# A change to a kernel

A Trainium2 kernel in raw Bass. Each change is traced through the code before it is run; then its result is given, and at the end why.

## The inputs

The reference program's inputs, by name, type and shape:

~~~text
x: float32 [16, 256, 256]
ctx_1024: float32 [16, 120, 256]
mask_BxSxS2_ik1: int32 [16, 256, 120]
L0_xattn_Wq: float32 [256, 256]
L0_xattn_Wkv: float32 [256, 512]
L0_ffn_W1: float32 [8, 256, 1024]
L0_ffn_b1: float32 [8, 1024]
L0_ffn_W2: float32 [8, 1024, 256]
L0_ffn_b2: float32 [8, 256]
L0_ffn_gate_W: float32 [256, 8]
L0_ffn_shared_W: float32 [256, 256]
L0_ffn_shared_b: float32 [256]
L0_ffn_gamma: float32 [256]
L0_ffn_beta: float32 [256]
L1_xattn_Wq: float32 [256, 256]
L1_xattn_Wk: float32 [256, 256]
L1_xattn_Wv: float32 [256, 256]
L1_ffn_weight: float32 [256, 256]
L1_ffn_bias: float32 [256]
~~~

## The kernel

This version passes the check below. Parts that the changes do not touch are left out, as marked.

~~~python
from collections import namedtuple
from contextlib import ExitStack
import numpy as np
import concourse.bass as bass
from concourse import mybir
from concourse.bass import IndirectOffsetOnAxis
F32 = mybir.dt.float32
BF16 = mybir.dt.bfloat16
I32 = mybir.dt.int32
U32 = mybir.dt.uint32
ALU = mybir.AluOpType
ACT = mybir.ActivationFunctionType
AX = mybir.AxisListType
P = 128
B, S, D = 16, 256, 256
TOK = B * S
TILES = TOK // P
# ... lines 18 to 21 left out
E, HID = 8, 1024
# ... lines 23 to 42 left out
def ge(eng, sem, value):
    if isinstance(value, int) and value <= 0:
        return
    eng.wait_ge(sem, value)
# ... lines 47 to 53 left out
def build(nc, x, ctx, mask, wq0, wkv0, w1, b1, w2, b2, gate_w, shared_w, shared_b, gamma, beta,
# ... lines 55 to 62 left out
    with outer:
# ... lines 64 to 80 left out
        attention = attention_phase(nc, sem, past, ident, shared, logits, w1_sb, s_w1, w1, w2_sb, s_w2, w2,
                        x, ctx, wq0, wkv0, gate_w, shared_w, shared_b, beta, x2_d, xn2_d)
# ... lines 83 to 93 left out
        second = dict(
            wv=late("c_wv", [P, KC, D]), wkq=late("c_wkq", [P, KC, D]),
            wdT=late("c_wdT", [P, KC, D]), gam=late("c_gamma", [P, D]), fb=late("c_fb", [P, D]),
            bound=late("c_bound", [P, B, 2, CTX]), half=late("c_minus_half", [P, 2]),
# ... lines 98 to 136 left out
def attention_phase(nc, sem, past, ident, shared, logits, w1_sb, s_w1, w1, w2_sb, s_w2, w2,
                    x, ctx, wq0, wkv0, gate_w, shared_w, shared_b, beta, x2_d, xn2_d):
    st = ExitStack()
    with st:
# ... lines 141 to 144 left out
        SG = D + E
        RG = 4
        PAIR = 2 * CTX
        wq = sb("a_wq", [P, KC, D])
        wkv = sb("a_wkv", [P, KC, 2 * D])
        wsg = sb("a_wsg", [P, KC, SG])
        sb_bc = sb("a_shared_b", [P, D])
        bet = sb("a_beta", [P, D])
# ... lines 153 to 157 left out
        xn = xin
        xnT = sb("a_xnT", [P, KC, S])
        ctx_t = sb("a_ctx", [P, D])
        ctxT = sb("a_ctxT", [P, KC, CTX])
        qT = sb("a_qT", [P, KC, S])
        kT = sb("a_kT", [P, KC, CTX])
        kbd = sb("a_kbd", [P, KC, 2, CTX])
        vaug = [sb(f"a_vaug{i}", [P, H, VB]) for i in range(2)]
        mx = [sb(f"a_max{h}", [P, 8]) for h in range(2)]
        pr = [sb(f"a_probs{h}", [P, 8, CTX]) for h in range(2)]
        pT = [sb(f"a_probsT{h}", [P, 4, P]) for h in range(2)]
        oT = sb("a_oT", [P, 4, P])
        rinv = sb("a_rinv", [P, H])
        xres = [sb(f"a_xres{u}", [P, D]) for u in range(2)]
        x2 = [sb(f"a_x2_{u}", [P, D]) for u in range(2)]
        xn2 = [sb(f"a_xn2_{u}", [P, D]) for u in range(2)]
        xn2T = sb("a_xn2T", [P, KC, P])
        bn1 = sb("a_bn1", [P, 2, 6])
        mv1 = sb("a_mv1", [P, 2, 2])
        ve1 = sb("a_var_eps1", [P, 2])
        rstd1 = sb("a_rstd1", [P, 2])
        bn2 = sb("a_bn2", [P, 6])
        mv2 = sb("a_mv2", [P, 2])
        ve2 = sb("a_var_eps2", [P, 1])
        rstd2 = sb("a_rstd2", [P, 1])
        S_ps = ps("a_S", [P, RG, 512])
        T_ps = [ps(f"a_T{h}", [P, 512]) for h in range(2)]
        O_ps = ps("a_O", [P, 512])
        M_ps = ps("a_M", [P, 512])
        ctxT_ps = T_ps[0][:, 0:KC * CTX].rearrange("p (k n) -> p k n", k=KC)
        xnT_ps = T_ps[1][:, :].rearrange("p (k n) -> p k n", k=KC)
        v_ps = T_ps[1][0:CTX, 0:D]
        k_ps = O_ps[:, 0:KC * CTX].rearrange("p (k n) -> p k n", k=KC)
        q_ps = O_ps[:, :].rearrange("p (k n) -> p k n", k=KC)
        s_wq, s_wkv, s_wsg, s_sbb = (sem(f"a_{n}_loaded") for n in ("wq", "wkv", "wsg", "sb"))
        s_bet = sem("a_beta_loaded")
        s_const = sem("a_constants")
        s_vinit = sem("a_vaug_set")
        s_xin = sem("a_xin_loaded")
        s_ctx = sem("a_ctx_loaded")
        s_xres = [sem(f"a_xres{u}_loaded") for u in range(2)]
        s_st1 = sem("a_ln1_stats")
        s_r1 = sem("a_ln1_inverse_std")
        s_xn = sem("a_xn_ready")
        s_xnT_p = sem("a_xnT_psum")
        s_xnT = sem("a_xnT_ready")
        s_ctxT_p = sem("a_ctxT_psum")
        s_ctxT = sem("a_ctxT_ready")
        s_k_p = sem("a_k_psum")
        s_k = sem("a_k_ready")
        s_kbd = sem("a_kbd_ready")
        s_q_p = sem("a_q_psum")
        s_q = sem("a_q_ready")
        s_v_p = sem("a_v_psum")
        s_v = sem("a_v_ready")
        s_S = sem("a_scores")
        s_mx = sem("a_max_ready")
        s_sub = sem("a_scores_less_max")
        s_exp = sem("a_exp_ready")
        s_T_p = sem("a_probsT_psum")
        s_T = sem("a_probsT_ready")
        s_pv = sem("a_pv_psum")
        s_oT = sem("a_oT_ready")
        s_ob = sem("a_attn_psum")
        s_rinv = sem("a_rinv_ready")
        s_att = sem("a_attn_scaled")
        s_x2 = sem("a_x2_ready")
        s_x2b = sem("a_x2_beta_ready")
        s_st2 = sem("a_ln2_stats")
        s_r2 = sem("a_ln2_inverse_std")
        s_xn2 = sem("a_xn2_ready")
        s_x2st = [sem(f"a_x2_{u}_stored") for u in range(2)]
        s_xn2st = [sem(f"a_xn2_{u}_stored") for u in range(2)]
        s_xn2T_p = sem("a_xn2T_psum")
        s_xn2T = sem("a_xn2T_ready")
        s_sg_p = sem("a_shared_gate_psum")
        s_sg = sem("a_shared_gate_read")
        x_b = x.rearrange("b (u p) d -> b p u d", p=P)
        x_t = x.rearrange("b (u p) d -> (b u p) d", p=P)
        def batch(b):
# ... lines 238 to 263 stand in the diff
                rows = E * HID // B
                cols = rows // P * D
                sp.dma_start(w2_sb[:, b * cols:(b + 1) * cols]
# ... lines 267 to 301 stand in the diff
        def gpsimd(pool):
            pool.memset(ident[:], 0.0).then_inc(s_const, 1)
            pool.memset(band[:], 1.0).then_inc(s_const, 1)
            pool.memset(half[:], -0.5).then_inc(s_const, 1)
            for i in range(2):
                pool.memset(vaug[i][:], 0.0).then_inc(s_vinit, 1)
            pool.wait_ge(s_vinit, 2)
            for i in range(2):
                pool.memset(vaug[i][:, :, DH:DH + 1], 1.0).then_inc(s_vinit, 1)
            pool.wait_ge(s_const, 3)
            pool.affine_select(out=ident[:], in_=ident[:], compare_op=ALU.not_equal, fill=1.0,
                               base=0, pattern=[[-1, P]], channel_multiplier=1
                               ).then_inc(s_const, 1)
            pool.affine_select(out=band[:], in_=band[:], compare_op=ALU.is_ge, fill=0.0,
                               base=0, pattern=[[-DH, 8]], channel_multiplier=1
                               ).then_inc(s_const, 1)
            pool.wait_ge(s_const, 5)
            pool.affine_select(out=band[:], in_=band[:], compare_op=ALU.is_ge, fill=0.0,
                               base=DH - 1, pattern=[[DH, 8]], channel_multiplier=-1
                               ).then_inc(s_const, 1)
            pool.wait_ge(s_const, 6)
            pool.tensor_tensor(odd[:], band[:, 0:4], band[:, 4:8], ALU.add
                               ).then_inc(s_const, 1)
            pool.wait_ge(s_const, 7)
            pool.tensor_tensor(hmask[:], odd[:, 0:2], odd[:, 2:4], ALU.add
# ... lines 327 to 353 stand in the diff
                    i = pool.tensor_tensor(
# ... lines 355 to 413 stand in the diff
                ge(pe, s_sub, 2 * t)
                for h in range(2):
                    for r in range(RG):
                        rows = slice(32 * r, 32 * r + 32)
                        i = pe.matmul(S_ps[:, r, h * PAIR:(h + 1) * PAIR],
                                      qT[rows, h, u * P:(u + 1) * P],
                                      kbd[rows, h].rearrange("p j c -> p (j c)"),
# ... lines 421 to 434 stand in the diff
                                  pT[q % 2][0:CTX, j, :],
# ... lines 436 to 529 stand in the diff
                i.then_inc(s_st1, 1)
                dve.wait_ge(s_st1, 2 * b + 1)
                for v in range(2):
# ... lines 533 to 538 stand in the diff
                                          rstd1[:, v:v + 1], ALU.subtract, ALU.mult)
                i.then_inc(s_xn, 1)
            def scores_of(h):
# ... lines 542 to 551 stand in the diff
                    pr[h][:].rearrange("p (r j) c -> p r j c", r=RG), scores_of(h),
# ... lines 553 to 558 stand in the diff
                dve.wait_ge(s_rinv, t + 1)
                ge(dve, s_x2st[t % 2], 16 * (t // 2))
                dve.tensor_tensor(x2[t % 2][:].rearrange("p (h v) -> p h v", v=DH),
                                  heads[:, :, 0:DH],
# ... lines 563 to 689 stand in the diff
def routing_phase(nc, sem, past, b1_rows, b1, b2_bc, b2, s_b12, shared, logits,
                  weights12, gather_idx, slot_idx, scatter_idx, tile_expert, acc_d, w_d):
    st = ExitStack()
    with st:
        def sb(name, shape, dt=F32):
            return st.enter_context(nc.sbuf_tensor(name, shape, dt))
        def ps(name, shape, dt=F32):
            return st.enter_context(nc.psum_tensor(name, shape, dt))
        TE = TILES * E
        NS = SLOT_TILES
        GT = 4
        GC = 2 * GT
        GROUPS = TILES // GT
        ones_b = sb("r_ones", [P, P], BF16)
        before_b = sb("r_before", [P, P], BF16)
        down_i = sb("r_down_i", [P, E], I32)
        down = sb("r_down", [P, E])
        zeros_b = sb("r_zeros", [P, 2 * SLOT_TILES], BF16)
        iota_i = sb("r_iota_i", [P, P], I32)
        iota = sb("r_iota", [P, P], BF16)
        iota_f = sb("r_iota_f", [P, P])
        choice_i = sb("r_choice_i", [P, 2], I32)
        tnum_i = sb("r_tnum_i", [P, TILES], I32)
        mx = sb("r_mx", [P, TILES])
        pb = sb("r_probs", [P, TILES, E])
        sm = sb("r_sum", [P, TILES])
        rest = sb("r_rest", [P, TILES, E])
        oh = [sb(f"r_choice{k}", [P, TILES, E]) for k in range(2)]
        sel = sb("r_sel", [P, TE], BF16)
        best = sb("r_best", [P, TILES])
        tmp = sb("r_tmp", [P, TILES, E])
        pk = sb("r_pk", [P, 2, TILES])
        cum = [sb(f"r_cum{i}", [P, TILES, E]) for i in range(2)]
        nt_i = sb("r_ntiles_i", [P, E], I32)
        nt = [sb(f"r_ntiles{i}", [P, E]) for i in range(5)]
        pos = sb("r_pos", [P, TILES, E])
        posk = sb("r_posk", [P, TILES, 2])
        posk_i = sb("r_posk_i", [P, TILES, 2], I32)
        lo_i = sb("r_lo_i", [P, TILES, 2], I32)
        hi_i = sb("r_hi_i", [P, TILES, 2], I32)
        lo = sb("r_lo", [P, TILES * 2], BF16)
        hi = sb("r_hi", [P, TILES * 2], BF16)
        choice = sb("r_choice", [P, 2])
        tnum_b = sb("r_tnum_b", [P, TILES, 2], BF16)
        oh_lo = [sb(f"r_oh_lo{k}", [P, GC, P], BF16) for k in range(2)]
        is_hi = [sb(f"r_is_hi{k}", [P, GC, NS], BF16) for k in range(2)]
        oh_hi = [sb(f"r_oh_hi{k}", [P, GC, 2, NS], BF16) for k in range(2)]
        val = sb("r_val", [P, NS])
        val2 = sb("r_val2", [P, NS])
        dummy = sb("r_dummy_row", [P, NS])
        dummy_i = sb("r_dummy_row_i", [P, NS], I32)
        ends = sb("r_ends", [P, NS, E])
        te = sb("r_te", [P, NS])
        W_ps = ps("r_W", [P, TE])
        C_ps = ps("r_C", [P, TE])
        V_ps = ps("r_V", [P, 2, NS])
        s_c = sem("r_constants")
        s_g = sem("r_shared_gelu")
        s_sh = sem("r_shared_stored")
        s_d = sem("r_vector_step")
        s_shift = sem("r_logits_less_max")
        s_exp = sem("r_exp")
        s_sel = sem("r_selection")
        s_cnt = sem("r_counts")
        s_hl = sem("r_slots_ready")
        s_oh = sem("r_tiles_found")
        s_lo = sem("r_places_found")
        s_cp = sem("r_choice_parts")
        s_tp = sem("r_tile_parts")
        s_v = sem("r_onehots_used")
        s_val = sem("r_values_psum")
        s_wt = sem("r_weights_ready")
        s_wst = sem("r_weights_stored")
        s_tab = sem("r_tables_ready")
        def after_attention(eng):
            for s, value in past["attention"]:
                eng.wait_ge(s, value)
        def gpsimd(pool):
            after_attention(pool)
            pool.memset(ones_b[:], 1.0).then_inc(s_c, 1)
# ... lines 770 to 798 left out
        def vector(dve):
# ... lines 800 to 876 left out
            def one_hots(g, k):
                cols = bass.ds(g * GC, GC)
                if not isinstance(g, int):
                    dve.wait_ge(s_v, g - 1)
# ... lines 881 to 926 left out
        def tensor(pe):
# ... lines 928 to 932 left out
            def add_values(g, k):
# ... lines 934 to 940 left out
                i.then_inc(s_v, 1)
# ... lines 942 to 946 left out
        def sync(sp):
# ... lines 948 to 958 left out
            sp.dma_start(b2_bc[:], b2.rearrange("e d -> (e d)").partition_broadcast(P)
# ... lines 960 to 968 left out
def expert_phase(nc, sem, past, ident, w1_sb, w2_sb, b1_rows, b2_bc, s_w1, s_w2, s_b12,
# ... lines 970 to 972 left out
    with st:
# ... lines 974 to 988 left out
        wq = sb("b_wq", [P, KC, D])
# ... lines 990 to 992 left out
        vq, mg = wq, wk
# ... lines 994 to 1015 left out
        s_q = sem("b_quantise_step")
# ... lines 1017 to 1025 left out
        def sync(sp):
            for s, value in past["tables"]:
                sp.wait_ge(s, value)
            for dst, src in ((wk, wk1), (wq, wq1), (second["wv"], wv1)):
# ... lines 1030 to 1033 left out
            for dst, src in ((second["gam"], gamma), (second["fb"], ffn_b)):
                sp.dma_start(dst[:], src.partition_broadcast(P)).then_inc(second["s_vec"], 16)
# ... lines 1036 to 1075 left out
        def tensor(pe):
# ... lines 1077 to 1136 left out
            def body(n, i, first, last):
                if first:
                    pe.wait_ge(s_w2, 16 * B)
# ... lines 1140 to 1148 left out
                if early(n, 5):
                    pe.wait_ge(s_pre, WKT)
                    turn_weights(wq)
# ... lines 1152 to 1157 left out
        def vector(dve):
# ... lines 1159 to 1179 left out
            def done(ins):
                ins.then_inc(s_q, 1)
                steps[0] += 1
                dve.wait_ge(s_q, steps[0])
# ... lines 1184 to 1212 left out
            dve.wait_ge(s_w1, 16 * B)
# ... lines 1214 to 1218 left out
            def body(n, i, first, last):
# ... lines 1220 to 1225 left out
                for part in range(B // 4):
# ... lines 1227 to 1271 left out
def second_phase(nc, sem, past, ident, second, x2_d, acc_d, ctx, out):
    st = ExitStack()
    with st:
# ... lines 1275 to 1285 left out
        gT, vv = ring("c_gT", [P, KC, CTX], n=B), ring("c_v", [P, D], n=B)
# ... lines 1287 to 1336 left out
        s_xnT_p = sem("c_xnT_psum")
        s_xnT = sem("c_xnT_ready")
        s_ctxT_p = sem("c_ctxT_psum")
        s_ctxT = sem("c_ctxT_ready")
# ... lines 1341 to 1343 left out
        s_v = sem("c_v_ready")
# ... lines 1345 to 1366 left out
        def exists(n):
            return 0 <= n < B
# ... lines 1369 to 1374 left out
        CYCLES = range(-2, B + 2)
# ... lines 1376 to 1378 left out
        def sync(sp):
# ... lines 1380 to 1404 left out
            for n in range(CTX_RING, B):
                load_context(n)
            for c in CYCLES:
# ... lines 1408 to 1413 left out
            for i in range(2):
                sp.wait_ge(s_ost[i], 8 * B)
        def gpsimd(pool):
# ... lines 1417 to 1451 left out
            for c in CYCLES:
# ... lines 1453 to 1463 left out
        def vector(dve):
# ... lines 1465 to 1481 left out
            def residual(n):
                i = n % 2
                dve.wait_ge(NA.s_r, NA.inverse(n))
                dve.wait_ge(s_cen, n + 1)
                dve.wait_ge(s_x2_in[n % RING], loaded(n))
                for u in range(2):
                    j = dve.scalar_tensor_tensor(out=x3[n % RING][:, u, :], in0=cen[i][:, u, :],
                                                 scalar=NA.rstd[i][:, u:u + 1],
                                                 in1=x2[n % RING][:, u, :],
                                                 op0=ALU.mult, op1=ALU.add)
                j.then_inc(s_x3, 1)
# ... lines 1493 to 1527 left out
            for c in CYCLES:
# ... lines 1529 to 1541 left out
                if exists(c + 2):
                    n = c + 2
                    residual(n)
                    dve.wait_ge(s_x3, n + 1)
                    stats(N3, x3[n % RING], n)
        def scalar(act):
# ... lines 1548 to 1554 left out
            def normalise_x3(n):
                ge(act, s_xnT_p, n - 1)
# ... lines 1557 to 1560 left out
            def keep_xnT(n):
                act.wait_ge(s_xnT_p, n + 1)
                ge(act, s_z_p, n - 1)
                act.copy(xnT[n % 2][:], xnT_ps[:]).then_inc(s_xnT, 1)
            def keep_context(n):
                act.wait_ge(s_ctxT_p, n + 1)
                ge(act, s_v_p, n - 1)
                act.copy(ctxT[n % 2][:], ctxT_ps).then_inc(s_ctxT, 1)
            def keep_projected(n):
                if exists(n + 1):
                    keep_context(n + 1)
# ... lines 1572 to 1574 left out
                act.copy(vv[n][0:CTX, :], v_ps).then_inc(s_v, 1)
# ... lines 1576 to 1604 left out
            keep_context(0)
            for n in range(EARLY):
                keep_projected(n)
            for c in CYCLES:
# ... lines 1609 to 1625 left out
        def tensor(pe):
# ... lines 1627 to 1647 left out
            def turn_context(n):
                pe.wait_ge(s_ctx_in[n % CTX_RING], 16 * (n // CTX_RING) + 16)
                ge(pe, s_ctxT, n)
                for k in range(KC):
                    j = pe.transpose(ctxT_ps[:, k, :],
                                     ctx_t[n % CTX_RING][0:CTX, k * P:(k + 1) * P],
                                     ident[0:CTX, 0:CTX])
                j.then_inc(s_ctxT_p, 1)
            def turn_rows(n):
                pe.wait_ge(s_xn3, n + 1)
                ge(pe, s_xnT, n)
# ... lines 1659 to 1662 left out
                j.then_inc(s_xnT_p, 1)
            def project_context(n):
                if exists(n + 1):
                    turn_context(n + 1)
                pe.wait_ge(s_ctxT, n + 1)
# ... lines 1668 to 1673 left out
                ge(pe, s_v, n)
# ... lines 1675 to 1678 left out
            def scores(n):
                pe.wait_ge(s_g, n + 1)
                pe.wait_ge(s_xnT, n + 1)
                ge(pe, s_z, n)
                ge(pe, s_pT, n)
                for u in range(2):
                    for k in range(KC):
                        j = pe.matmul(z_ps[:, u, :], xnT[n % 2][:, k, u * P:(u + 1) * P],
                                      gT[n][:, k, :], start=(k == 0), stop=(k == KC - 1))
                j.then_inc(s_z_p, 1)
            def turn_probs(n):
                pe.wait_ge(s_e, n + 1)
                ge(pe, s_pT, n)
                for u in range(2):
                    j = pe.transpose(pT_ps[:, u, :], pr[n % 2][:, u, :], ident[:])
                j.then_inc(s_pT_p, 1)
            def weigh(n):
                pe.wait_ge(s_pT, n + 1)
                pe.wait_ge(s_v, n + 1)
                ge(pe, s_x4, n)
                for u in range(2):
                    j = pe.matmul(o_ps[:, u, :], pT[n % 2][0:CTX, u, :], vv[n][0:CTX, :],
                                  start=True, stop=True)
                j.then_inc(s_o_p, 1)
            turn_context(0)
# ... lines 1704 to 1707 left out
            for c in CYCLES:
                if exists(c):
                    turn_probs(c)
                    weigh(c)
# ... lines 1712 to 1715 left out
                if exists(c + 1):
                    scores(c + 1)
# ... lines 1718 to 1727 left out
def kernel(**inputs):
# ... lines 1729 to 1740 left out
    return r.results[0]["result"].reshape(B, S, D)
~~~

## The check

Each version is built for the chip and then run in the instruction-level simulator with its race detector on. The run must end, and the outputs must be finite and agree with the reference within bounds. A version can fail by a data race, a semaphore race, a deadlock, NaN or inf, wrong values, a read of memory that it has not written, or a refusal by the build. The simulator fills memory that was never written with NaN and refuses most reads of bytes that still belong to an earlier tile.

## Change 1, to the kernel above

~~~diff
--- before.py
+++ after.py
@@ -238,26 +238,39 @@
             return 0 <= b < B
         def tile(t):
             return 0 <= t < TILES
+        CYCLES = range(-2, B + 2)
         def sync(sp):
             def load_x(b):
+                if not batch(b):
+                    return
                 ge(sp, s_xnT_p, b)
                 sp.dma_start(xin[:], x_b[b]).then_inc(s_xin, 16)
             def load_ctx(b):
+                if not batch(b):
+                    return
                 ge(sp, s_ctxT_p, b)
                 sp.dma_start(ctx_t[0:CTX, :], ctx[b]).then_inc(s_ctx, 16)
             def load_residual(t):
+                if not tile(t):
+                    return
                 ge(sp, s_x2, t - 1)
                 sp.dma_start(xres[t % 2][:], x_t[t * P:(t + 1) * P, :]
                              ).then_inc(s_xres[t % 2], 16)
             def store_x2(t):
+                if not tile(t):
+                    return
                 sp.wait_ge(s_x2b, t + 1)
                 sp.dma_start(x2_d[t * P:(t + 1) * P, :], x2[t % 2][:]
                              ).then_inc(s_x2st[t % 2], 16)
             def store_xn2(t):
+                if not tile(t):
+                    return
                 sp.wait_ge(s_xn2, t + 1)
                 sp.dma_start(xn2_d[t * P:(t + 1) * P, :], xn2[t % 2][:]
                              ).then_inc(s_xn2st[t % 2], 16)
             def load_expert_weights(b):
+                if not batch(b):
+                    return
                 sp.dma_start(w1_sb[:, b * HID:(b + 1) * HID],
                              w1.rearrange("e d h -> (e d) h")[b * P:(b + 1) * P, :]
                              ).then_inc(s_w1, 16)
@@ -267,35 +280,28 @@
                              .rearrange("p (c d) -> p c d", d=D),
                              w2.rearrange("e h d -> (e h) d")[b * rows:(b + 1) * rows, :]
                              .rearrange("(c p) d -> p c d", p=P)).then_inc(s_w2, 16)
-            load_x(0)
-            load_ctx(0)
-            sp.dma_start(wkv[:], wkv0.rearrange("(k p) n -> p k n", p=P)).then_inc(s_wkv, 16)
-            sp.dma_start(wq[:], wq0.rearrange("(k p) n -> p k n", p=P)).then_inc(s_wq, 16)
-            load_x(1)
-            load_ctx(1)
-            load_residual(0)
-            load_residual(1)
-            sp.dma_start(sb_bc[:], shared_b.partition_broadcast(P)).then_inc(s_sbb, 16)
-            sp.dma_start(bet[:], beta.partition_broadcast(P)).then_inc(s_bet, 16)
-            sp.dma_start(wsg[:, :, 0:D], shared_w.rearrange("(k p) n -> p k n", p=P)
-                         ).then_inc(s_wsg, 16)
-            sp.dma_start(wsg[:, :, D:SG], gate_w.rearrange("(k p) n -> p k n", p=P)
-                         ).then_inc(s_wsg, 16)
-            for t in range(TILES):
-                b, u = t // 2, t % 2
-                if u == 0:
-                    load_expert_weights(b)
-                if tile(t - 2):
-                    store_xn2(t - 2)
-                    store_x2(t - 2)
-                if u == 0 and batch(b + 2):
-                    load_x(b + 2)
-                    load_ctx(b + 2)
-                if t >= 1 and tile(t + 1):
-                    load_residual(t + 1)
-            for t in (TILES - 2, TILES - 1):
-                store_xn2(t)
-                store_x2(t)
+            def load_weights():
+                sp.dma_start(wkv[:], wkv0.rearrange("(k p) n -> p k n", p=P)).then_inc(s_wkv, 16)
+                sp.dma_start(wq[:], wq0.rearrange("(k p) n -> p k n", p=P)).then_inc(s_wq, 16)
+                sp.dma_start(sb_bc[:], shared_b.partition_broadcast(P)).then_inc(s_sbb, 16)
+                sp.dma_start(bet[:], beta.partition_broadcast(P)).then_inc(s_bet, 16)
+                sp.dma_start(wsg[:, :, 0:D], shared_w.rearrange("(k p) n -> p k n", p=P)
+                             ).then_inc(s_wsg, 16)
+                sp.dma_start(wsg[:, :, D:SG], gate_w.rearrange("(k p) n -> p k n", p=P)
+                             ).then_inc(s_wsg, 16)
+            for b in CYCLES:
+                t = 2 * b
+                load_x(b + 2)
+                store_xn2(t - 3)
+                store_x2(t - 2)
+                load_ctx(b + 2)
+                if b == CYCLES[0]:
+                    load_weights()
+                load_residual(t + 1)
+                load_expert_weights(b)
+                store_x2(t - 1)
+                store_xn2(t - 2)
+                load_residual(t)
             for u in range(2):
                 sp.wait_ge(s_x2st[u], 16 * B)
                 sp.wait_ge(s_xn2st[u], 16 * B)
@@ -327,27 +333,39 @@
                                ).then_inc(s_const, 1)
             pool.wait_ge(s_const, 8)
             def inverse_std1(b):
+                if not batch(b):
+                    return
                 pool.wait_ge(s_st1, 2 * b + 2)
                 pool.tensor_scalar(ve1[:], mv1[:, :, 1], EPS, None, ALU.add).then_inc(s_r1, 1)
                 pool.wait_ge(s_r1, 2 * b + 1)
                 ge(pool, s_xn, b)
                 pool.tensor_tensor(rstd1[:], ve1[:], half[:], ALU.pow).then_inc(s_r1, 1)
             def inverse_std2(t):
+                if not tile(t):
+                    return
                 pool.wait_ge(s_st2, 2 * t + 2)
                 pool.tensor_scalar(ve2[:], mv2[:, 1:2], EPS, None, ALU.add).then_inc(s_r2, 1)
                 pool.wait_ge(s_r2, 2 * t + 1)
                 ge(pool, s_xn2, t)
                 pool.tensor_tensor(rstd2[:], ve2[:], half[:, 0:1], ALU.pow).then_inc(s_r2, 1)
             def residual(t):
+                if not tile(t):
+                    return
                 pool.wait_ge(s_att, t + 1)
                 pool.wait_ge(s_xres[t % 2], 16 * (t // 2) + 16)
                 pool.tensor_tensor(x2[t % 2][:], x2[t % 2][:], xres[t % 2][:], ALU.add
                                    ).then_inc(s_x2, 1)
             def add_beta(t):
+                if not tile(t):
+                    return
+                if t == 0:
+                    pool.wait_ge(s_bet, 16)
                 pool.wait_ge(s_xn2, t + 1)
                 pool.tensor_tensor(x2[t % 2][:], x2[t % 2][:], bet[:], ALU.add
                                    ).then_inc(s_x2b, 1)
             def key_blocks(b):
+                if not batch(b):
+                    return
                 pool.wait_ge(s_k, b + 1)
                 ge(pool, s_S, 2 * b)
                 for k in range(KC):
@@ -355,59 +373,74 @@
                         kbd[:, k], kT[:, k].unsqueeze(1).broadcast_to([P, 2, CTX]),
                         hmask[:].unsqueeze(2).broadcast_to([P, 2, CTX]), ALU.mult)
                 i.then_inc(s_kbd, 1)
-            inverse_std1(0)
-            key_blocks(0)
-            inverse_std1(1)
-            pool.wait_ge(s_bet, 16)
-            for t in range(TILES):
-                b, u = t // 2, t % 2
-                if tile(t - 2):
-                    add_beta(t - 2)
-                if u == 1 and batch(b + 1):
-                    key_blocks(b + 1)
-                if tile(t - 1):
-                    residual(t - 1)
-                    inverse_std2(t - 1)
-                if u == 1 and batch(b + 2):
-                    inverse_std1(b + 2)
-            add_beta(TILES - 2)
-            residual(TILES - 1)
-            inverse_std2(TILES - 1)
-            add_beta(TILES - 1)
+            for b in CYCLES:
+                t = 2 * b
+                residual(t - 2)
+                inverse_std2(t - 2)
+                residual(t - 1)
+                key_blocks(b + 1)
+                inverse_std2(t - 1)
+                add_beta(t - 2)
+                inverse_std1(b + 2)
+                add_beta(t - 1)
         def tensor(pe):
             def turn_context(b):
+                if not batch(b):
+                    return
                 pe.wait_ge(s_ctx, 16 * b + 16)
+                ge(pe, s_T, 4 * (2 * b - 3) + 3)
                 for k in range(KC):
                     i = pe.transpose(ctxT_ps[:, k, :], ctx_t[0:CTX, k * P:(k + 1) * P],
                                      ident[0:CTX, 0:CTX])
                 i.then_inc(s_ctxT_p, 1)
             def turn_inputs(b):
+                if not batch(b):
+                    return
                 pe.wait_ge(s_xn, b + 1)
+                ge(pe, s_T, 4 * (2 * b - 3) + 4)
                 for k in range(KC):
                     for v in range(2):
                         i = pe.transpose(xnT_ps[:, k, v * P:(v + 1) * P],
                                          xn[:, v, k * P:(k + 1) * P], ident[:])
                 i.then_inc(s_xnT_p, 1)
             def keys(b):
+                if not batch(b):
+                    return
+                if b == 0:
+                    pe.wait_ge(s_wkv, 16)
                 pe.wait_ge(s_ctxT, b + 1)
+                ge(pe, s_oT, 2 * b - 2)
                 for m in range(KC):
                     for k in range(KC):
                         i = pe.matmul(k_ps[:, m, :], wkv[:, k, m * P:(m + 1) * P],
                                       ctxT[:, k, :], start=(k == 0), stop=(k == KC - 1))
                 i.then_inc(s_k_p, 1)
             def queries(b):
+                if not batch(b):
+                    return
+                if b == 0:
+                    pe.wait_ge(s_wq, 16)
                 pe.wait_ge(s_xnT, b + 1)
+                ge(pe, s_oT, 2 * b - 1)
+                pe.wait_ge(s_k, b + 1)
                 for m in range(KC):
                     for k in range(KC):
                         i = pe.matmul(q_ps[:, m, :], wq[:, k, m * P:(m + 1) * P],
                                       xnT[:, k, :], start=(k == 0), stop=(k == KC - 1))
                 i.then_inc(s_q_p, 1)
             def values(b):
+                if not batch(b):
+                    return
+                pe.wait_ge(s_ctxT, b + 1)
+                pe.wait_ge(s_xnT, b + 1)
+                ge(pe, s_T, 4 * (2 * b - 2) + 4)
                 for k in range(KC):
                     i = pe.matmul(v_ps, ctxT[:, k, :], wkv[:, k, D:2 * D],
                                   start=(k == 0), stop=(k == KC - 1))
                 i.then_inc(s_v_p, 1)
             def scores(t):
+                if not tile(t):
+                    return
                 b, u = t // 2, t % 2
                 pe.wait_ge(s_kbd, b + 1)
                 pe.wait_ge(s_q, b + 1)
@@ -421,14 +454,30 @@
                                       start=True, stop=True, skip_group_check=True)
                 i.then_inc(s_S, 1)
             def turn_probs(t, q):
+                if not tile(t):
+                    return
                 pe.wait_ge(s_exp, 2 * t + q // 2 + 1)
                 ge(pe, s_T, 4 * t + q - 1)
+                later = t // 2 + 2 if batch(t // 2 + 1) else 0
+                if (t % 2, q) == (0, 0):
+                    ge(pe, s_ctxT, later)
+                if (t % 2, q) == (0, 1):
+                    ge(pe, s_xnT, later)
+                if (t % 2, q) == (1, 1):
+                    ge(pe, s_v, later)
                 for j in range(4):
                     i = pe.transpose(T_ps[q % 2][0:CTX, j * P:(j + 1) * P],
                                      pr[q // 2][:, 4 * (q % 2) + j, :], ident[:])
                 i.then_inc(s_T_p, 1)
             def weigh(t, q):
+                if not tile(t):
+                    return
                 pe.wait_ge(s_T, 4 * t + q + 1)
+                if q == 0:
+                    pe.wait_ge(s_v, t // 2 + 1)
+                    ge(pe, s_oT, t)
+                    if batch(t // 2 + 1):
+                        pe.wait_ge((s_k, s_q)[t % 2], t // 2 + 2)
                 for j in range(4):
                     i = pe.matmul(O_ps[VB * j:VB * (j + 1), q * P:(q + 1) * P],
                                   vaug[t // 2 % 2][0:CTX, 4 * q + j, :],
@@ -436,94 +485,70 @@
                                   start=True, stop=True, skip_group_check=True)
                 i.then_inc(s_pv, 1)
             def turn_back(t):
+                if not tile(t):
+                    return
                 pe.wait_ge(s_oT, t + 1)
                 ge(pe, s_sg, t - 1)
                 for q in range(4):
                     i = pe.transpose(M_ps[:, q * P:(q + 1) * P], oT[:, q, :], ident[:])
                 i.then_inc(s_ob, 1)
             def turn_xn2(t):
+                if not tile(t):
+                    return
                 pe.wait_ge(s_xn2, t + 1)
+                pe.wait_ge(s_att, min(t + 2, TILES))
+                if t == TILES - 1:
+                    pe.wait_ge(s_sg, t)
                 for k in range(KC):
                     i = pe.transpose(M_ps[:, k * P:(k + 1) * P],
                                      xn2[t % 2][:, k * P:(k + 1) * P], ident[:])
                 i.then_inc(s_xn2T_p, 1)
             def shared_gate(t):
+                if not tile(t):
+                    return
+                if t == 0:
+                    pe.wait_ge(s_wsg, 32)
                 pe.wait_ge(s_xn2T, t + 1)
                 for k in range(KC):
                     i = pe.matmul(M_ps[:, 0:SG], xn2T[:, k, :], wsg[:, k, :],
                                   start=(k == 0), stop=(k == KC - 1))
                 i.then_inc(s_sg_p, 1)
             pe.wait_ge(s_const, 8)
-            turn_context(0)
-            turn_inputs(0)
-            pe.wait_ge(s_wkv, 16)
-            keys(0)
-            pe.wait_ge(s_xnT, 1)
-            values(0)
-            pe.wait_ge(s_wq, 16)
-            pe.wait_ge(s_k, 1)
-            queries(0)
-            pe.wait_ge(s_v, 1)
-            for t in range(TILES):
-                b, u = t // 2, t % 2
+            for b in CYCLES:
+                t = 2 * b
                 scores(t)
-                if tile(t - 1):
-                    turn_probs(t - 1, 2)
-                    turn_probs(t - 1, 3)
-                    weigh(t - 1, 2)
-                    weigh(t - 1, 3)
-                if batch(b + 1):
-                    if u == 0:
-                        turn_context(b + 1)
-                        turn_inputs(b + 1)
-                    else:
-                        values(b + 1)
-                if tile(t - 1):
-                    turn_back(t - 1)
-                if batch(b + 1):
-                    if u == 0:
-                        keys(b + 1)
-                    else:
-                        queries(b + 1)
-                if tile(t - 2):
-                    if t == 2:
-                        pe.wait_ge(s_wsg, 32)
-                    pe.wait_ge(s_att, t)
-                    turn_xn2(t - 2)
-                if batch(b + 1) and u == 0:
-                    pe.wait_ge(s_ctxT, b + 2)
+                turn_probs(t - 1, 1)
+                weigh(t - 1, 0)
+                turn_probs(t - 1, 2)
+                turn_xn2(t - 3)
+                weigh(t - 1, 1)
+                turn_probs(t - 1, 3)
+                weigh(t - 1, 2)
+                turn_context(b + 1)
+                shared_gate(t - 3)
+                weigh(t - 1, 3)
+                turn_inputs(b + 1)
                 turn_probs(t, 0)
-                if batch(b + 1):
-                    if u == 0:
-                        pe.wait_ge(s_xnT, b + 2)
-                    else:
-                        pe.wait_ge(s_v, b + 2)
+                keys(b + 1)
                 turn_probs(t, 1)
-                if tile(t - 2):
-                    shared_gate(t - 2)
-                ge(pe, s_oT, t)
-                pe.wait_ge(s_v, b + 1)
-                if batch(b + 1):
-                    if u == 0:
-                        pe.wait_ge(s_k, b + 2)
-                    else:
-                        pe.wait_ge(s_q, b + 2)
+                turn_back(t - 1)
+                scores(t + 1)
                 weigh(t, 0)
+                turn_probs(t, 2)
                 weigh(t, 1)
-            t = TILES - 1
-            turn_probs(t, 2)
-            turn_probs(t, 3)
-            weigh(t, 2)
-            weigh(t, 3)
-            turn_back(t)
-            pe.wait_ge(s_att, t + 1)
-            turn_xn2(t - 1)
-            shared_gate(t - 1)
-            pe.wait_ge(s_sg, t)
-            turn_xn2(t)
-            shared_gate(t)
+                turn_xn2(t - 2)
+                turn_probs(t, 3)
+                weigh(t, 2)
+                shared_gate(t - 2)
+                weigh(t, 3)
+                values(b + 1)
+                queries(b + 1)
+                turn_probs(t + 1, 0)
+                turn_back(t)
         def vector(dve):
             def stats1(b):
+                if not batch(b):
+                    return
                 dve.wait_ge(s_xin, 16 * b + 16)
                 for v in range(2):
                     i = dve.bn_stats(bn1[:, v, :], xin[:, v, :])
@@ -533,6 +558,8 @@
                     i = dve.bn_aggr(mv1[:, v, :], bn1[:, v, :])
                 i.then_inc(s_st1, 1)
             def normalise1(b):
+                if not batch(b):
+                    return
                 dve.wait_ge(s_r1, 2 * b + 2)
                 for v in range(2):
                     i = dve.tensor_scalar(xn[:, v, :], xin[:, v, :], mv1[:, v, 0:1],
@@ -542,10 +569,14 @@
                 return S_ps[:, :, h * PAIR:(h + 1) * PAIR].rearrange("p r (j c) -> p r j c",
                                                                      c=CTX)
             def largest(t, h):
+                if not tile(t):
+                    return
                 dve.wait_ge(s_S, t + 1)
                 dve.tensor_reduce(mx[h][:].rearrange("p (r j) -> p r j", r=RG), scores_of(h),
                                   AX.X, ALU.max).then_inc(s_mx, 1)
             def less_max(t, h):
+                if not tile(t):
+                    return
                 dve.wait_ge(s_mx, 2 * t + h + 1)
                 ge(dve, s_T_p, 4 * (t - 1) + 2 * h + 2)
                 dve.tensor_tensor(
@@ -553,6 +584,8 @@
                     mx[h][:].rearrange("p (r j) -> p r j", r=RG).unsqueeze(3)
                     .broadcast_to([P, RG, 2, CTX]), ALU.subtract).then_inc(s_sub, 1)
             def over_sums(t):
+                if not tile(t):
+                    return
                 dve.wait_ge(s_ob, t + 1)
                 heads = M_ps[:, :].rearrange("p (h v) -> p h v", v=VB)
                 dve.reciprocal(rinv[:], heads[:, :, DH]).then_inc(s_rinv, 1)
@@ -563,127 +596,134 @@
                                   rinv[:].unsqueeze(2).broadcast_to([P, H, DH]), ALU.mult
                                   ).then_inc(s_att, 1)
             def stats2(t):
+                if not tile(t):
+                    return
                 dve.wait_ge(s_x2, t + 1)
                 dve.bn_stats(bn2[:], x2[t % 2][:]).then_inc(s_st2, 1)
                 dve.wait_ge(s_st2, 2 * t + 1)
                 dve.bn_aggr(mv2[:], bn2[:]).then_inc(s_st2, 1)
             def normalise2(t):
+                if not tile(t):
+                    return
                 dve.wait_ge(s_r2, 2 * t + 2)
                 ge(dve, s_xn2T_p, t - 1)
                 ge(dve, s_xn2st[t % 2], 16 * (t // 2))
                 dve.tensor_scalar(xn2[t % 2][:], x2[t % 2][:], mv2[:, 0:1], rstd2[:],
                                   ALU.subtract, ALU.mult).then_inc(s_xn2, 1)
             def keep_shared(t):
+                if not tile(t):
+                    return
+                if t == 0:
+                    dve.wait_ge(s_sbb, 16)
                 dve.wait_ge(s_sg_p, t + 1)
                 dve.tensor_tensor(shared[:, t * D:(t + 1) * D], M_ps[:, 0:D], sb_bc[:], ALU.add)
                 dve.tensor_copy(logits[:, t * E:(t + 1) * E], M_ps[:, D:SG]).then_inc(s_sg, 1)
-            stats1(0)
-            normalise1(0)
-            dve.wait_ge(s_xnT_p, 1)
-            stats1(1)
-            normalise1(1)
-            dve.wait_ge(s_sbb, 16)
-            for t in range(TILES):
-                b, u = t // 2, t % 2
+            for b in CYCLES:
+                t = 2 * b
                 largest(t, 0)
                 less_max(t, 0)
-                if tile(t - 1):
-                    over_sums(t - 1)
+                normalise1(b + 1)
                 largest(t, 1)
+                keep_shared(t - 3)
                 less_max(t, 1)
-                if tile(t - 1):
-                    stats2(t - 1)
-                if u == 1 and batch(b + 2):
-                    stats1(b + 2)
-                if tile(t - 2):
-                    keep_shared(t - 2)
-                if tile(t - 1):
-                    normalise2(t - 1)
-                if u == 1 and batch(b + 2):
-                    normalise1(b + 2)
-            t = TILES - 1
-            over_sums(t)
-            stats2(t)
-            keep_shared(t - 1)
-            normalise2(t)
-            keep_shared(t)
+                stats2(t - 2)
+                over_sums(t - 1)
+                normalise2(t - 2)
+                largest(t + 1, 0)
+                stats2(t - 1)
+                less_max(t + 1, 0)
+                largest(t + 1, 1)
+                normalise2(t - 1)
+                keep_shared(t - 2)
+                less_max(t + 1, 1)
+                stats1(b + 2)
+                over_sums(t)
         def scalar(act):
             load_exp_and_log(nc, act)
             act.wait_ge(s_const, 4)
             def keep_context(b):
+                if not batch(b):
+                    return
                 act.wait_ge(s_ctxT_p, b + 1)
                 ge(act, s_v_p, b)
+                ge(act, s_k_p, b)
                 act.copy(ctxT[:], ctxT_ps).then_inc(s_ctxT, 1)
             def keep_inputs(b):
+                if not batch(b):
+                    return
                 act.wait_ge(s_xnT_p, b + 1)
                 ge(act, s_q_p, b)
                 act.copy(xnT[:], xnT_ps).then_inc(s_xnT, 1)
             def keep_keys(b):
+                if not batch(b):
+                    return
                 act.wait_ge(s_k_p, b + 1)
                 ge(act, s_kbd, b)
                 act.copy(kT[:], k_ps).then_inc(s_k, 1)
             def keep_queries(b):
+                if not batch(b):
+                    return
                 act.wait_ge(s_q_p, b + 1)
                 ge(act, s_S, 2 * b)
                 act.copy(qT[:], q_ps).then_inc(s_q, 1)
             def keep_values(b):
+                if not batch(b):
+                    return
+                if b == 0:
+                    act.wait_ge(s_vinit, 4)
                 act.wait_ge(s_v_p, b + 1)
                 ge(act, s_pv, 8 * (b - 1))
                 act.copy(vaug[b % 2][0:CTX, :, 0:DH],
                          v_ps.rearrange("p (h v) -> p h v", v=DH)).then_inc(s_v, 1)
             def exponents(t, h):
+                if not tile(t):
+                    return
                 act.wait_ge(s_sub, 2 * t + h + 1)
                 act.activation(pr[h][:], pr[h][:], ACT.Exp, scale=DH ** -0.5
                                ).then_inc(s_exp, 1)
             def keep_probs(t, q):
+                if not tile(t):
+                    return
                 act.wait_ge(s_T_p, 4 * t + q + 1)
                 ge(act, s_pv, 4 * t + q - 1)
                 act.copy(pT[q % 2][0:CTX].rearrange("p j n -> p (j n)"), T_ps[q % 2][0:CTX, :]
                          ).then_inc(s_T, 1)
             def keep_oT(t):
+                if not tile(t):
+                    return
                 act.wait_ge(s_pv, 4 * t + 4)
                 ge(act, s_ob, t)
                 act.copy(oT[:].rearrange("p q n -> p (q n)"), O_ps[:, :]).then_inc(s_oT, 1)
             def keep_xn2T(t):
+                if not tile(t):
+                    return
                 act.wait_ge(s_xn2T_p, t + 1)
                 ge(act, s_sg_p, t)
                 act.copy(xn2T[:].rearrange("p k n -> p (k n)"), M_ps[:, 0:D]
                          ).then_inc(s_xn2T, 1)
-            keep_context(0)
-            keep_inputs(0)
-            keep_keys(0)
-            act.wait_ge(s_vinit, 4)
-            keep_values(0)
-            keep_queries(0)
-            for t in range(TILES):
-                b, u = t // 2, t % 2
-                if tile(t - 1):
-                    keep_probs(t - 1, 2)
-                    keep_probs(t - 1, 3)
-                    keep_oT(t - 1)
-                if batch(b + 1):
-                    if u == 0:
-                        keep_context(b + 1)
-                        keep_inputs(b + 1)
-                    else:
-                        keep_values(b + 1)
+            for b in CYCLES:
+                t = 2 * b
                 exponents(t, 0)
-                if batch(b + 1):
-                    if u == 0:
-                        keep_keys(b + 1)
-                    else:
-                        keep_queries(b + 1)
-                if tile(t - 2):
-                    keep_xn2T(t - 2)
+                keep_context(b + 1)
+                keep_oT(t - 1)
+                keep_inputs(b + 1)
                 keep_probs(t, 0)
+                keep_keys(b + 1)
+                exponents(t, 1)
                 keep_probs(t, 1)
-                exponents(t, 1)
-            t = TILES - 1
-            keep_probs(t, 2)
-            keep_probs(t, 3)
-            keep_oT(t)
-            keep_xn2T(t - 1)
-            keep_xn2T(t)
+                keep_probs(t, 2)
+                keep_xn2T(t - 2)
+                keep_probs(t, 3)
+                keep_oT(t)
+                exponents(t + 1, 0)
+                keep_queries(b + 1)
+                keep_values(b + 1)
+                keep_probs(t + 1, 0)
+                exponents(t + 1, 1)
+                keep_probs(t + 1, 1)
+                keep_probs(t + 1, 2)
+                keep_xn2T(t - 1)
+                keep_probs(t + 1, 3)
         past["attention"] = ((s_sg, TILES), (s_x2b, TILES))
         past["rows_stored"] = tuple((s, 16 * B) for s in s_x2st + s_xn2st)
         return Programs(sync, gpsimd, tensor, vector, scalar)
~~~

### Trace

1. The diff by hunks.
- sync: guards on loaders; the preamble and tile loop become `for b in CYCLES` (-2..17), with `load_weights` in cycle -2. Touches xin, ctx_t, xres, x2, xn2, s_xin, s_ctx.
- gpsimd: guards; new order; the `s_bet` wait moves into `add_beta(0)`.
- tensor: waits move into the helpers or are added there (s_T, s_oT, s_k, s_ctxT, s_xnT, s_v, s_att, s_sg among them); new order. Touches T_ps, O_ps, M_ps, S_ps.
- vector: guards; new order; the `s_sbb` wait moves.
- scalar: guards; an added `ge(act, s_k_p, b)`; new order.

2. Tensor order in a middle cycle b, t=2b: scores(t), tp(t-1,1), w(t-1,0), tp(t-1,2), turn_xn2(t-3), w(t-1,1), tp(t-1,3), w(t-1,2), turn_context(b+1), shared_gate(t-3), w(t-1,3), turn_inputs(b+1), tp(t,0), keys(b+1), tp(t,1), turn_back(t-1), scores(t+1), w(t,0), tp(t,2), w(t,1), turn_xn2(t-2), tp(t,3), w(t,2), shared_gate(t-2), w(t,3), values(b+1), queries(b+1), tp(t+1,0), turn_back(t). Tile t+1's remaining turns run in the next cycle as t-1.

3. T_ps[0]. Sequence: tp(t-1,2), context(b+1), tp(t,0), tp(t,2), tp(t+1,0). `turn_context` waits `ge(pe, s_T, 4 * (2 * b - 3) + 3)`; for batch b+1 that is 4(t-1)+3, so keep_probs(t-1,2) has read the bank. tp(t,0) waits s_ctxT to t//2+2 = b+2, which is keep_context(b+1). tp(t,2) waits s_T ≥ 4t+1. tp(t+1,0) waits s_T ≥ 4t+3, so keep_probs(t,2) is done. Closed.

4. T_ps[1]. Sequence: tp(t-1,3), inputs(b+1), tp(t,1), tp(t,3), values(b+1), tp(t+1,1). Inputs wait s_T ≥ 4(t-1)+4. tp(t,1) waits s_xnT ≥ b+2. tp(t,3) waits s_T ≥ 4t+2. values(b+1) waits 4t+4. tp(t+1,1) waits `ge(pe, s_v, later)` = b+2. For b=-1, inputs(0) and values(0): values(0) waits s_xnT ≥ 1, which keep_inputs(0) gives. At batch 15, `later` is 0, and tp waits on s_T for q-1: tp(t,0) then waits 4t-1, covering tile t-1 q=2. Closed.

5. O_ps. Sequence: w(t-1,0..3), keys(b+1), w(t,0..3), queries(b+1), w(t+1,...). `keys(b+1)` waits s_oT ≥ 2(b+1)-2 = t, meaning keep_oT(t-1). `queries(b+1)` waits s_oT ≥ t+1, keep_oT(t). w(t,0) waits s_k ≥ b+2; w(t+1,0) waits s_q ≥ b+2. For b=-1, keys(0), then queries(0) waits s_k ≥ 1. Closed.

6. M_ps. Sequence in one cycle: turn_xn2(t-3), shared_gate(t-3), turn_back(t-1), turn_xn2(t-2), shared_gate(t-2), turn_back(t). turn_xn2(t-3) waits s_att ≥ t-1, which is tile t-2's scaling; the preceding turn_back is turn_back(t-2), so it matches. turn_back(t-1) waits s_sg ≥ t-2, which is keep_shared(t-3). turn_xn2(t-2) waits s_att ≥ t, over_sums(t-1). turn_back(t) waits s_sg ≥ t-1, keep_shared(t-2). shared_gate overwrites the transposed block after s_xn2T. In the last cycles, b=16, t=32: turn_xn2(29), shared_gate(29), turn_back(31), turn_xn2(30) waits s_att ≥ 32, shared_gate(30). b=17: turn_xn2(31) waits min(33,32) and s_sg ≥ 31. Closed.

7. Could the S_ps reader order break? scores(t) waits s_sub ≥ 2t. DVE subtracts tile t-1 entirely first. The qT rewrite, keep_queries(b+1), waits s_S ≥ 2b+2 = t+2; scores(t+1) precedes queries on PE. kbd for batch b+1 waits s_S ≥ 2(b+1). Closed. S_ps is written while DVE reads only after s_sub, so no bank overlap arises.

8. SBUF reuse in attention. pr[h]: less_max(t,h) waits s_T_p ≥ 4(t-1)+2h+2. pT[q%2] waits s_pv. oT: keep_oT waits s_ob ≥ t. xnT: keep_inputs(b) waits s_q_p ≥ b. ctxT waits s_v_p and s_k_p; with values now after keys, either suffices. xin: load_x(b) waits s_xnT_p ≥ b, which implies normalise1(b-1). mv1 is rewritten by the bn_aggr of stats1(b+2), whose wait on s_st1 for the bn_stats before it also covers normalise1(b+1); the Pool read of mv1 precedes s_r1, on which normalise1 waited. rstd1 waits s_xn. x2[t%2]: over_sums waits for the store, itself after add_beta. Is the xres load safe? load_residual(t) waits s_x2 ≥ t-1, i.e. residual(t-2). bn2/mv2 with stats2(t-1) after normalise2(t-2): the wait on s_st2 for the bn_stats of stats2(t-1) also covers normalise2(t-2) before bn_aggr rewrites mv2, and earlier reads of mv2 by Pool precede s_r2. xn2T waits s_sg_p ≥ t. xn2 waits s_xn2T_p ≥ t-1. Closed.

9. Deadlock, middle cycle b, PE blocking points. scores(t) needs s_q ≥ b+1 and s_kbd ≥ b+1, both from the previous cycle. tp(t-1,1) needs s_T ≥ 4(t-1), s_v ≥ b+1 when t-1 is odd, and exponents(t-1,0).
ACT order in cycle b-1 ends: exp(t-1,0), keep_queries(b), keep_values(b), kp(t-1,0), exp(t-1,1), kp(t-1,1), kp(t-1,2), keep_xn2T(t-3), kp(t-1,3).
PE issues values(b) then queries(b); ACT takes queries then values. queries(b) does not wait s_v, so this is consistent. But exp(t-1,0) comes before keep_queries: it needs less_max(t-1,0), from scores(t-1), already issued. Good.

10. kp(t-1,1) then kp(t-1,2) then keep_xn2T(t-3), against PE tp(t-1,2), turn_xn2(t-3), w(t-1,1), tp(t-1,3). kp(t-1,2) waits s_pv ≥ 4(t-1)+1 = w(t-1,0), done. turn_xn2(t-3) needs s_xn2 ≥ t-2, normalise2(t-3), DVE cycle b-1, and s_att ≥ t-1, over_sums(t-2), DVE's last item of b-1. kp(t-1,3) needs s_pv for w(t-1,1), after turn_xn2. DVE in b-1 reaches over_sums(t-2), needing turn_back(t-2), the last PE item of b-1. Consistent.

11. DVE in cycle b: largest/less_max(t,0) waits s_T_p ≥ 4(t-1)+2 (tp(t-1,1)); normalise1(b+1); largest(t,1); keep_shared(t-3) after shared_gate(t-3); less_max(t,1) needs tp(t-1,3); stats2(t-2); over_sums(t-1) needs turn_back(t-1).
PE before turn_back(t-1): turn_inputs needs s_xn (normalise1, earlier); shared_gate(t-3) needs keep_xn2T(t-3), ACT end of b-1; tp(t,0) needs exp(t,0) and s_ctxT ≥ b+2; tp(t,1) needs s_T ≥ 4t and s_xnT. keys(b+1) needs keep_oT(t-1). ACT: exp(t,0), keep_context(b+1), keep_oT(t-1), keep_inputs, kp(t,0), keep_keys, exp(t,1), kp(t,1), kp(t,2). keep_context needs turn_context, before w(t-1,3). Consistent. exp(t,1) needs less_max(t,1), reached before over_sums.

12. Then scores(t+1) needs s_sub ≥ 2t+2. w(t,0) needs s_k ≥ b+2. tp(t,2) needs exp(t,1). turn_xn2(t-2) needs normalise2(t-2) (Pool inverse_std2(t-2)) and over_sums(t-1). kp(t,2) waits s_pv for w(t,0); keep_xn2T(t-2), kp(t,3) after w(t,1); keep_oT(t). DVE: normalise2(t-2), largest(t+1,0), stats2(t-1), less_max(t+1,0) needs s_T_p ≥ 4t+2, normalise2(t-1), keep_shared(t-2), less_max(t+1,1) needs tp(t,3), stats1(b+2), over_sums(t) needs turn_back(t). turn_back(t) follows tp(t+1,0), which needs exp(t+1,0). Consistent.

13. normalise2(t-1) waits `ge(dve, s_xn2T_p, t - 1)`, with index t-1: s_xn2T_p ≥ t-2, i.e. turn_xn2(t-3). Done. It needs xn2 store of t-3: sync runs store_xn2(t-3) early in the cycle. Pool: residual(t-2), inverse_std2(t-2), residual(t-1), key_blocks(b+1), inverse_std2(t-1), add_beta(t-2) after normalise2(t-2), inverse_std1(b+2) after stats1(b+2), add_beta(t-1). residual(t-1) needs over_sums(t-1), and key_blocks(b+1) needs keep_keys, ahead of it. over_sums(t) needs s_x2st for store t-2; sync stores it in cycle b after load_x(b+2).

14. Sync middle: load_x(b+2) waits s_xnT_p ≥ b+2, turn_inputs(b+1), ahead in cycle b. store_xn2(t-3), store_x2(t-2) needs add_beta(t-2). load_ctx. load_residual(t+1) waits s_x2 ≥ t, residual(t-1). store_x2(t-1) needs add_beta(t-1), which follows inverse_std1(b+2), which needs stats1(b+2) and so load_x(b+2), first. over_sums(t) before add_beta(t-1)? It waits s_x2st for t-2 only. load_residual(t), last in cycle b, needs s_x2 ≥ t-1. Its consumer residual(t) is in Pool cycle b+1. Good.

15. First trips: b=-2: loads x(0), ctx(0), weights; stats1(0), inverse_std1(0). b=-1: load_x(1) waits s_xnT_p ≥ 1; load_residual(-1) is skipped; normalise1(0), context(0), inputs(0), keys(0), values(0), queries(0); keep_context(0), keep_inputs(0), keep_keys(0), keep_queries(0), keep_values(0); key_blocks(0). `load_residual(0)` comes at b=0, residual(1) too. load_weights issues `s_wsg` twice, total 32, matched. load_expert_weights covers 0..15.

16. Does over_sums race on x2 with its store or add_beta? `ge(dve, s_x2st[t % 2], 16 * (t // 2))` covers it. add_beta(t) waits s_xn2 ≥ t+1, and stats precede normalise. The shared s_x2st semaphore per parity has one DMA in flight. s_xin and s_ctx: the next load waits on the consumer, so no two are in flight. s_r1 on Pool: ve1 rewrite follows stats. `pool.wait_ge(s_r2, 2t+1)`: the first increment of t needs Pool's prior pow; ve2 rewritten by inverse_std2(t-1) while the pow of t-2 may be unfinished? It first waits s_st2 ≥ 2(t-1)+2; stats2(t-1) sits after normalise2(t-2) on DVE, which waits s_r2. Closed.

17. DVE s_st2: bn_aggr of t-1 after its own wait; bn2 rewrite by stats2(t-1) follows the prior aggr, which normalise2(t-2) waited for via s_r2. mv2 is rewritten by bn_aggr after its wait on s_st2, which also covers normalise2(t-2)'s read. rstd2 is rewritten after s_xn2. keep_shared(t): tensor_add carries no increment, but the following copy does on the same FIFO. rinv: over_sums(t) rewrites after stats2(t-1) has waited s_x2 ≥ t, which follows the previous multiply through s_att.

18. The riskiest access is the M_ps interleave, closed by `pe.wait_ge(s_att, min(t + 2, TILES))` and `ge(pe, s_sg, t - 1)`. Ring order and waits agree on all engines, including the drain cycles 16 and 17. The forecast is a pass, with residual risk in a missed cross-engine cycle.

Verdict before the run: it passes the check (chance of passing: 80 in 100).

### Result

The version failed with a data race.

~~~text
PsumBankConflict: PSUM bank conflict (core 0): PE WRITE(a_T1) and the earlier Activation READ(a_T1) both use PSUM bank 5, partitions 0-31, and nothing orders them: the earlier instruction is Activation instruction #5 and engine PE is only synchronized with Activation instructions through #4.
Prior Instruction I-17643 : ACT TensorCopy wait:S[a_v_psum]>=1 out=[dt.float32@a_vaug0_set:[[512, 120], [32, 16], [1, 16]]] in=[dt.float32@a_T1_set:[[512, 120], [1, 256]]]  update:S[a_v_ready]++1
Current Instruction I-2438 :  PE Matmult wait:S[a_xn_ready]>=2 out=[dt.float32@a_T1_set:[[512, 128], [1, 128]]] in=[dt.float32@ident_set:[[128, 128], [1, 128]], dt.float32@a_xin_set:[[512, 128], [1, 128]]] start_tensor_calc=True stop_tensor_calc=True is_transpose=True tile_size=(128, 128) tile_position=(0, 0) 
~~~

## Trying a fix

The ACT line waits `a_v_psum` >= 1 and raises `a_v_ready`: it is `keep_values(0)`, instruction #5, reading `a_T1`. The PE line waits `a_xn_ready` >= 2: it is `turn_inputs(1)`, in cycle 0. Its added guard `ge(pe, s_T, 4 * (2 * b - 3) + 4)` is 0 at b = 1, so it waits for nothing; tile -1 has no turns. `scores(0)` waits `s_q`, raised by `keep_queries(0)`, instruction #4, and the new ACT order puts `keep_values(0)` after it. From batch 2 on, `turn_probs(t, 1)` of an odd tile has already waited on `s_v`. Step 4 overlooked the pair `values(0)`, `turn_inputs(1)`. A repair must order `turn_inputs(b)` after `keep_values(b - 1)`; there the wait stands beside the overwrite. `turn_context(1)` and `keys(1)` need none: `keys(0)` and `scores(0)` wait for their readers.

~~~diff
--- before.py
+++ after.py
@@ -399,4 +399,5 @@
                 pe.wait_ge(s_xn, b + 1)
                 ge(pe, s_T, 4 * (2 * b - 3) + 4)
+                ge(pe, s_v, b)
                 for k in range(KC):
                     for v in range(2):
~~~

`turn_inputs(1)` now waits for `s_v` >= 1, so the read of `a_T1` ends before the bank is overwritten; later batches wait for a count already reached. No cycle arises: `keep_values(b - 1)` precedes `keep_context(b)` on ACT and needs only `values(b - 1)`, issued a cycle earlier. The remaining risk is a second startup gap. `turn_back(1)` has no effective `s_sg` wait, but `turn_probs(2, 0)` follows `over_sums(0)` through `s_exp`, so a pass is likely. Chance of passing: 88 in 100.

The patched version passed the check.

The run confirms that `ge(pe, s_v, b)` cures the race and that the check finds no second fault; the patched version was not run on a chip. The overlap of `turn_inputs(1)` with `keep_values(0)` that it removes is the race itself. Running `keep_values` before `keep_queries` is another place to mend, untested. "needs only `values(b - 1)`" is false: `keep_values` also waits `s_pv`, and `s_vinit` at batch 0; both are met without `turn_inputs(b)`.

## Why change 1 failed

The rule is the Trainium skill's PSUM page: guard by bank and quadrant, since the chip neither arbitrates nor stalls. `v_ps` and `xnT_ps` both lie in `T_ps[1]`. The passing kernel protected them with `pe.wait_ge(s_v, 1)` before its loop. A chip could collide or overwrite values not yet copied; timing might usually hide it (not run).

The trace in hindsight. Step 4 went wrong: "Inputs wait s_T ≥ 4(t-1)+4. ... Closed." This was taken for a middle trip, where `turn_probs(t-1, 3)` stands between `values` and the next `turn_inputs`. Step 4 checked `values(0)` but not what follows it in the bank. Step 15 listed the first trips without redoing the banks. Running cycle 0 by hand would have shown the gap.

Step 9 noted that "ACT takes queries then values" but used it only for deadlock; it also means `s_q` cannot stand in for `s_v`.

Step 5 did not look at the same question for `keys(1)`, whose `s_oT` wait is also 0. There `scores(0)`, with its `s_q` wait, does close it, so that bank needs no mending.

Step 8's reason for `ctxT`, "with values now after keys, either suffices", is false. With `values` after `keys`, `s_v_p` covers both reads, while `s_k_p` alone says nothing of `values(b - 1)`. The rewrite is safe because `keep_context(b)` waits for `s_v_p` too, and for `turn_context(b)`, which follows `values(b - 1)` on PE. The last sentence of step 7 is unclear: it is `scores(t)` that writes after `s_sub`, and the DVE first reads after `s_S`.

Step 18's "Ring order and waits agree on all engines" is false for the same reason: it names the drain cycles and leaves out the first ones.

To carry over. When a preamble is folded into a guarded loop, evaluate each `ge` threshold in the first cycles: where it falls to 0 or below and the helpers in between return early, name another wait, direct or through a third engine, that orders the last access of another engine to that PSUM bank and quadrant, or to that reused buffer.
